# A change to a kernel

A Trainium2 kernel in Tile for eight cores. Each change is traced through the code before it is run; then its result is given, and at the end why.

## The inputs

From the reference program:

~~~python
kernel_name = 'mk_adj_preln_d2_adj_512_aa432c'
def setup_float32(seed: int = 0):
    np.random.seed(seed)
    _w = jnp.asarray
    def _rec_inputs():
        import jax
        import jax.numpy as jnp
        _gk = jax.random.key(0)
        x = -0.0003929 + 0.9999 * jax.random.normal(jax.random.fold_in(_gk, 1), (32, 512, 512), jnp.float32)
        _w = (1.0 + jnp.arange(512, dtype=jnp.float32)) ** -0.5
        _w = _w / _w.mean()
        _pij = jnp.clip(0.03125 * _w[:, None] * _w[None, :], 0.0, 1.0)
        _a = jax.random.uniform(jax.random.fold_in(_gk, 2), (32, 512, 512)) < _pij
        _a = jnp.logical_or(_a, jnp.eye(512, dtype=bool))
        _af = _a.astype(jnp.float32)
        _af = _af * jax.random.uniform(jax.random.fold_in(_gk, 3), (32, 512, 512), jnp.float32, 0.05, 1)
        adj = _af
        _nm = jnp.ones((32, 512), dtype=bool)
        nodemask = jnp.where(_nm, 1.0, 0.0).astype(jnp.float32)
        return x, adj, nodemask
    x, adj, nodemask = _rec_inputs()
    def _L0_gnn_setup():
        import jax, jax.numpy as jnp
        import numpy as np
        EPS = 1e-06
        key = jax.random.key(0)
        k1, k2, k3 = jax.random.split(key, 3)
        B, N, F, O = (8, 4096, 512, 512)
        x = jax.random.normal(k1, (B, N, F), dtype=jnp.float32)
        adj = jax.random.uniform(k2, (B, N, N), dtype=jnp.float32)
        W = jax.random.normal(k3, (O, 2 * F), dtype=jnp.float32) * (1.0 / np.sqrt(2 * F))
        return {'x': x, 'adj': adj, 'W': W}
    _L0_gnn_all = _L0_gnn_setup()
    _L0_gnn_in = {k: v for k, v in _L0_gnn_all.items() if k in ('W', )}
    del _L0_gnn_all
    def _L1_gnn_setup():
        import jax, jax.numpy as jnp
        import numpy as np
        B, N, IN_DIM, ATT_DIM = (2, 8192, 512, 512)
        key = jax.random.key(0)
        k1, k2, k3, k4 = jax.random.split(key, 4)
        X = jax.random.normal(k1, (B, N, IN_DIM), dtype=jnp.float32)
        adj = jax.random.uniform(k2, (B, N, N), dtype=jnp.float32)
        mask = jnp.ones((B, N), dtype=jnp.float32)
        Wqk = jax.random.normal(k3, (IN_DIM, 2 * ATT_DIM), dtype=jnp.float32) / np.sqrt(IN_DIM)
        Wv = jax.random.normal(k4, (IN_DIM, IN_DIM), dtype=jnp.float32) / np.sqrt(IN_DIM)
        return {'X': X, 'adj': adj, 'mask': mask, 'Wqk': Wqk, 'Wv': Wv}
    _L1_gnn_all = _L1_gnn_setup()
    _L1_gnn_in = {k: v for k, v in _L1_gnn_all.items() if k in ('Wqk', 'Wv', )}
    del _L1_gnn_all
    return {
        "x": x,
        "adj": adj,
        "nodemask": nodemask,
        "L0_gnn_W": _L0_gnn_in["W"],
        "L1_gnn_Wqk": _L1_gnn_in["Wqk"],
        "L1_gnn_Wv": _L1_gnn_in["Wv"],
    }
def setup_inputs():
    return {k: jnp.asarray(v).astype(jnp.bfloat16) for k, v in setup_float32(0).items()}
~~~

## The kernel

This version passes the check below.

~~~python
from concourse import bass, bass_isa, mybir
from concourse.masks import make_identity
from concourse.libnrt import PhysicalAddress, get_dma_mask_from_physical
from concourse.replica_groups import logical_to_physical_core_id
BF = mybir.dt.bfloat16
F32 = mybir.dt.float32
ACTF = mybir.ActivationFunctionType
ALU = mybir.AluOpType
NB = 4
C = 4
P = 128
N = 512
KB = 1024
ALL = ("core_a", "core_b", "hbm")
def input_shard_spec():
    return {
        "x": (ALL, None, None),
        "adj": (ALL, None, None),
        "nodemask": (ALL, None),
    }
def _sender_masks(arm):
    base = arm.logical - arm.logical % 8
    root = logical_to_physical_core_id(base)
    masks = [get_dma_mask_from_physical(logical_to_physical_core_id(base + r), root) for r in range(8)]
    return PhysicalAddress.from_phys(root), masks
def kernel(tc, ins, outs):
    from contextlib import ExitStack
    with ExitStack() as ctx:
        _kernel(ctx, tc, ins, outs[0])
def _kernel(ctx, tc, ins, out):
    nc = tc.nc
    x, adj, nodemask = ins["x"], ins["adj"], ins["nodemask"]
    w0, wqk, wv = ins["L0_gnn_W"], ins["L1_gnn_Wqk"], ins["L1_gnn_Wv"]
    inv_scale = float(N) ** -0.5
    const = ctx.enter_context(tc.sbuf_pool(name="const", bufs=1))
    keep = ctx.enter_context(tc.sbuf_pool(name="keep", bufs=1))
    big = ctx.enter_context(tc.sbuf_pool(name="big", bufs=1))
    sm = ctx.enter_context(tc.sbuf_pool(name="sm", bufs=2))
    psum = ctx.enter_context(tc.psum_pool(name="ps", bufs=8))
    pid = nc.sync.partition_id()
    is0 = pid == 0
    is0a = nc.scalar.partition_id() == 0
    Z = 56 * KB
    def early(shape, name, kb):
        return big.tile(shape, BF, name=name, offset=Z + kb * KB)
    w0t = early([P, 2 * C, N], "w0t", 0)
    wqt = early([P, C, N], "wqt", 8)
    wks = early([64, N], "wks", 12)
    wkt = early([P, C, 64], "wkt", 13)
    xs = [early([P, C, N], f"x{b}", 16 + 4 * b) for b in range(NB)]
    ats = [keep.tile([P, C, N], BF, name=f"at{b}") for b in range(NB)]
    x1s = [keep.tile([P, C, N], BF, name=f"x1_{b}") for b in range(NB)]
    h1s = [keep.tile([P, C, N], BF, name=f"h1_{b}") for b in range(NB)]
    h1ts = [keep.tile([P, C * C, P], BF, name=f"h1t{b}") for b in range(NB)]
    wvs = const.tile([P, C, N], BF, name="wvs")
    m = const.tile([P, 8, C * 64], BF, name="m")
    m_own = const.tile([P, C * 64], BF, name="m_own")
    maskr = const.tile([NB * C, P], BF, name="maskr")
    maskc = const.tile([P, NB * C], F32, name="maskc")
    smask = const.tile([P, NB * C], F32, name="smask")
    epsc = const.tile([P, 1], F32, name="epsc")
    nc.vector.memset(epsc[:], 1e-5)
    def dma_t(out_ap, in_ap):
        return nc.sync.dma_start_transpose(out=out_ap, in_=in_ap)
    def rows_of(t, b):
        return t[b].rearrange("(c p) f -> p c f", p=P)
    def load_x(b):
        return nc.sync.dma_start(out=xs[b][:], in_=rows_of(x, b))
    def load_adj(b):
        return nc.sync.dma_start(out=h1s[b][:], in_=rows_of(adj, b))
    for c, queue in enumerate([nc.sync, nc.scalar, nc.sync, nc.scalar]):
        queue.dma_start(out=xs[0][:, c, :], in_=rows_of(x, 0)[:, c, :])
    nc.scalar.dma_start(out=maskr[:], in_=nodemask[:, :].rearrange("b (c p) -> (b c) p", p=P))
    nc.scalar.preload_act_table_set("natural_log_exp_and_others")
    for d in (C, C + 2):
        dma_t(w0t[:, d : d + 2, :], w0[:, d * P : (d + 2) * P])
    dma_t(w0t[:, :C, :], w0[:, :N])
    load_x(1)
    load_adj(1)
    dma_t(ats[0][:], adj[0])
    load_x(2)
    load_adj(2)
    identb = const.tile([P, P], BF, name="identb")
    make_identity(nc, identb[:])
    ones = const.tile([P, 1], BF, name="ones")
    nc.vector.memset(ones[:], 1.0)
    onesf = const.tile([P, P], F32, name="onesf")
    nc.vector.memset(onesf[:], 1.0)
    warm = early([P, N], "warm", 14)
    nc.vector.memset(warm[:], 0.0)
    pw = psum.tile([P, N], F32, name="pw", tag="mm")
    for _ in range(8):
        nc.tensor.matmul(pw[:], warm[:, :P], warm[:], start=True, stop=True)
    def in_order(insts):
        for a, b in zip(insts, insts[1:]):
            tc.add_manual_dep(
                b.ins, a.ins.name,
                mybir.DependencyInfo(mybir.DependencyClass.NoSync, mybir.DependencyReason.DATA), reason="in_order",
            )
    def row_stats(src, mv, chunks, after=None, name=None):
        for c in chunks:
            st = sm.tile([P, 6], F32, name="st", bufs=4)
            bn = nc.vector.bn_stats(out=st[:], in_=src[:, c, :])
            if name:
                note(name, bn)
            if c == 0 and after is not None:
                in_order([after, bn])
            nc.vector.bn_aggr(out=mv[:, c, :], in_=st[:])
    def center_relu(src, mv, dst, c):
        return nc.vector.tensor_scalar(
            out=dst[:, c, :], in0=src[:, c, :], scalar1=mv[:, c, 0:1], scalar2=0.0, op0=ALU.subtract, op1=ALU.max
        )
    def inv_std(mv, rs):
        ln = nc.scalar.activation(rs, mv[:, :, 1], ACTF.Ln, bias=epsc[:])
        return ln, nc.scalar.activation(rs, rs, ACTF.Exp, scale=-0.5)
    steps = {}
    def note(name, inst):
        steps.setdefault(name, []).append(inst)
        return inst
    hts, rdegs, rs0s, rs1s = {}, {}, {}, {}
    def inv_deg(b, deg):
        rdeg = rdegs[b] = sm.tile([P, C], F32, name="rdeg", bufs=4)
        note(f"inv{b}", nc.vector.tensor_scalar(out=deg[:], in0=deg[:], scalar1=1e-6, scalar2=None, op0=ALU.max))
        note(f"inv{b}", nc.vector.reciprocal(rdeg[:], deg[:]))
    def first_g():
        h = early([P, C, N], "h0", 32)
        ht = hts[0] = early([P, C * C, P], "ht0", 40)
        g = gs[0] = early([P, C, N], "g0", 48)
        mv = sm.tile([P, C, 2], F32, name="mv", bufs=4)
        rs = rs0s[0] = const.tile([P, C], F32, name="rs0")
        stats, aggrs, relus, copies = [], [], [], []
        for k in range(C):
            st = sm.tile([P, 6], F32, name="st", bufs=4)
            stats.append(nc.vector.bn_stats(out=st[:], in_=xs[0][:, k, :]))
            aggrs.append(nc.vector.bn_aggr(out=mv[:, k, :], in_=st[:]))
            relus.append(center_relu(xs[0], mv, h, k))
            pt = psum.tile([P, N], BF, name="pt0", tag="mm")
            for f in range(C):
                nc.tensor.transpose(pt[:, f * P : (f + 1) * P], h[:, k, f * P : (f + 1) * P], identb[:])
            copies.append(
                nc.scalar.copy(ht[:, k * C : (k + 1) * C, :], pt[:].rearrange("p (a b) -> p a b", a=C))
            )
            if k:
                g_chunk_mm(ht, k - 1)
        g_chunk_mm(ht, C - 1)
        ln, _ = inv_std(mv[:], rs[:])
        in_order(copies + [ln])
        order = stats[:1]
        for k in range(C):
            order += [aggrs[k]] + stats[k + 1 : k + 2] + [relus[k]]
        in_order(order)
        outs0 = [g_chunk_out(g, i, rs) for i in range(C)]
        steps["g0"] = outs0
        return relus[-1]
    def prep0(b, dve_after=None):
        h = early([P, C, N], f"h{b}", 32 + 4 * (b % 2))
        ht = hts[b] = early([P, C * C, P], f"ht{b}", 40 + 4 * (b % 2))
        mv = sm.tile([P, C, 2], F32, name="mv", bufs=4)
        rs = sm.tile([P, C], F32, name="rs", bufs=4)
        deg = sm.tile([P, C], F32, name="deg", bufs=4)
        row_stats(xs[b], mv, range(C), dve_after)
        steps[f"std{b}"] = list(inv_std(mv[:], rs[:]))
        for c in range(C):
            a = h1s[b][:, c, :]
            note(f"deg{b}", nc.scalar.activation(a, a, ACTF.Copy, accum_out=deg[:, c : c + 1]))
        inv_deg(b, deg)
        note(f"inv{b}", nc.vector.tensor_mul(rs[:], rs[:], deg[:]))
        if b == 1:
            for c in range(C):
                center_relu(xs[b], mv, h, c)
                last = nc.vector.tensor_scalar_mul(h[:, c, :], h[:, c, :], rs[:, c : c + 1])
        else:
            nb = sm.tile([P, C], F32, name="nb", bufs=4)
            negated = nc.vector.scalar_tensor_tensor(
                out=nb[:], in0=mv[:, :, 0], scalar=-1.0, in1=rs[:], op0=ALU.mult, op1=ALU.mult
            )
            note(f"inv{b}", negated)
            for c in range(C):
                last = nc.scalar.activation(
                    h[:, c, :], xs[b][:, c, :], ACTF.Relu, bias=nb[:, c : c + 1], scale=rs[:, c : c + 1]
                )
                note(f"h{b}", last)
        half = C // 2
        first = dma_t(ht[:, : half * C, :], h[:, :half, :].rearrange("p c f -> p (c f)"))
        in_order([first, dma_t(ht[:, half * C :, :], h[:, half:, :].rearrange("p c f -> p (c f)"))])
        return last, first
    gs, pgs = {}, {}
    def g_chunk_mm(ht, i):
        pg = pgs[i] = psum.tile([P, N], F32, name="pg", tag="mm")
        for f in range(C):
            nc.tensor.matmul(pg[:], ht[:, i * C + f, :], w0t[:, C + f, :], start=f == 0, stop=f == C - 1)
    def g_chunk_out(g, i, scale):
        return nc.scalar.activation(g[:, i, :], pgs[i][:], ACTF.Copy, scale=scale[:, i : i + 1])
    def layer0_g(b):
        g = gs[b] = early([P, C, N], f"g{b}", 48 + 4 * (b % 2))
        for i in range(C):
            g_chunk_mm(hts[b], i)
            note(f"g{b}", g_chunk_out(g, i, rdegs[b]))
    def layer0_first():
        at, ht, g = ats[0], hts[0], gs[0]
        x1 = x1s[0]
        for i in range(C):
            po = psum.tile([P, N], F32, name="po", tag="mm")
            for f in range(C):
                nc.tensor.matmul(po[:], ht[:, i * C + f, :], w0t[:, f, :], start=f == 0, stop=f == C - 1)
            note("y0", nc.scalar.activation(x1[:, i, :], po[:], ACTF.Copy, scale=rs0s[0][:, i : i + 1]))
        pd = psum.tile([P, C], F32, name="pd", tag="mm")
        for i in range(C):
            for j in range(C):
                nc.tensor.matmul(
                    pd[:, i : i + 1], at[:, j, i * P : (i + 1) * P], ones[:], start=j == 0, stop=j == C - 1
                )
        deg = sm.tile([P, C], F32, name="deg", bufs=4)
        note("inv0", nc.vector.tensor_copy(deg[:], pd[:]))
        inv_deg(0, deg)
        for i in range(C):
            pa = psum.tile([P, N], F32, name="pa", tag="mm")
            for j in range(C):
                nc.tensor.matmul(
                    pa[:], at[:, j, i * P : (i + 1) * P], g[:, j, :], start=j == 0, stop=j == C - 1
                )
            y = sm.tile([P, N], BF, name="y")
            total = nc.vector.scalar_tensor_tensor(
                out=y[:], in0=pa[:], scalar=rdegs[0][:, i : i + 1], in1=x1[:, i, :], op0=ALU.mult, op1=ALU.add
            )
            note("sum0", total)
            note("sum0", nc.vector.tensor_scalar(out=x1[:, i, :], in0=y[:], scalar1=0.0, scalar2=None, op0=ALU.max))
            nc.gpsimd.tensor_add(x1[:, i, :], x1[:, i, :], xs[0][:, i, :])
    def layer0(b):
        at, ht, g = ats[b], hts[b], gs[b]
        for i in range(C):
            po = psum.tile([P, N], F32, name="po", tag="mm")
            for f in range(C):
                nc.tensor.matmul(po[:], ht[:, i * C + f, :], w0t[:, f, :], start=f == 0, stop=False)
            for j in range(C):
                nc.tensor.matmul(po[:], at[:, j, i * P : (i + 1) * P], g[:, j, :], start=False, stop=j == C - 1)
            y = sm.tile([P, N], BF, name="y")
            note(f"y{b}", nc.scalar.activation(y[:], po[:], ACTF.Relu, scale=rdegs[b][:, i : i + 1]))
            nc.vector.tensor_add(x1s[b][:, i, :], y[:], xs[b][:, i, :])
    def prep1(b, after=None):
        h1 = h1s[b]
        mv = sm.tile([P, C, 2], F32, name="mv", bufs=4)
        rs = rs1s[b] = const.tile([P, C], F32, name=f"rs1_{b}")
        mr = sm.tile([P, C], F32, name="mr", bufs=4)
        row_stats(x1s[b], mv, range(C), after, name=f"stats1_{b}")
        for c in range(C):
            note(f"center1_{b}", center_relu(x1s[b], mv, h1, c))
        inv_std(mv[:], rs[:])
        nc.vector.tensor_mul(mr[:], maskc[:, b * C : (b + 1) * C], rs[:])
        if b == NB - 1:
            return mr
        dma_t(h1ts[b][:], h1[:].rearrange("p c f -> p (c f)"))
        if b == NB - 2:
            share_m()
        for c in range(C):
            nc.gpsimd.tensor_scalar_mul(h1[:, c, :], h1[:, c, :], mr[:, c : c + 1])
    def prep1_last(mr):
        h1, h1t = h1s[NB - 1], h1ts[NB - 1]
        for c in range(C):
            pt = psum.tile([P, N], BF, name="pt0", tag="mm")
            for f in range(C):
                nc.tensor.transpose(pt[:, f * P : (f + 1) * P], h1[:, c, f * P : (f + 1) * P], identb[:])
            nc.scalar.copy(h1t[:, c * C : (c + 1) * C, :], pt[:].rearrange("p (a b) -> p a b", a=C))
            nc.vector.tensor_scalar_mul(h1[:, c, :], h1[:, c, :], mr[:, c : c + 1])
    def setup_wk():
        pk = psum.tile([P, C, 64], BF, name="pk", tag="mm")
        for d in range(C):
            nc.tensor.transpose(pk[:, d, :], wks[:, d * P : (d + 1) * P], identb[0:64, 0:64])
        nc.scalar.copy(wkt[:], pk[:])
    def setup_m():
        pq = psum.tile([P, C, 64], F32, name="pq", tag="mm")
        for f in range(C):
            for d in range(C):
                nc.tensor.matmul(
                    pq[:, f, :], wqt[:, d, f * P : (f + 1) * P], wkt[:, d, :], start=d == 0, stop=d == C - 1
                )
        nc.scalar.copy(m_own[:], pq[:].rearrange("p a b -> p (a b)"))
    def share_m():
        fence = const.tile([P, NB - 1], BF, name="fence")
        for b in range(NB - 1):
            last = nc.gpsimd.tensor_copy(fence[:, b : b + 1], h1ts[b][:, C * C - 1, P - 1 : P])
        groups = [list(range(8))]
        tc.hold_ready_signals(groups, last.ins)
        with tc.collective(replica_groups=groups, shared_outs=[m[:]], sems=1) as cc:
            (sem,) = cc.sems
            inc = cc.remote_dma_broadcast_einops(m[:], m_own[:], remote_sem=sem, repeat="R p f -> S p R f")
            cc.wait_inc(sem, 16, acquire=[m[:]])
    def setup_mask():
        pm = psum.tile([P, NB * C], BF, name="pm", tag="mm")
        nc.tensor.transpose(pm[:], maskr[:], identb[0 : NB * C, 0 : NB * C])
        nc.vector.tensor_copy(maskc[:], pm[:])
        nc.vector.tensor_scalar_mul(smask[:], maskc[:], inv_scale)
    sems_used = [0]
    def slots(ranks):
        return slice(ranks[0] - 1, ranks[-1], ranks.step)
    def send(cc, b, i, cols):
        o = os[b]
        if b < NB - 2:
            groups = [range(1, 8)]
        elif b == NB - 2:
            groups = [range(1, 4), range(4, 8)]
        else:
            groups = [range(1, 3), range(4, 6), range(3, 8, 4), range(6, 7)]
        sems = cc.sems[sems_used[0] : sems_used[0] + len(groups)]
        sem_first = sems_used[0] == 0
        sems_used[0] += len(groups)
        for arm in tc.SwitchCoreId([mybir.EngineType.Pool], n=128):
            root, masks = _sender_masks(arm)
            r = arm.logical % 8
            if r:
                sem = next(s for s, ranks in zip(sems, groups) if r in ranks)
                cc.remote_dma(
                    recv[b][:, r - 1, i, cols], o[:, i, cols], remote_sem=sem, pid=root.pnc, routing_id=root.rid,
                    dma_engine_mask=masks[r],
                )
            else:
                if sem_first:
                    cc.wait_entry_barrier(synchronizes=[])
                for sem, ranks in zip(sems, groups):
                    count = sum(masks[k].bit_count() for k in ranks)
                    cc.wait_inc(sem, count, acquire=[recv[b][:, slots(ranks), i, cols]])
        rows = slice(i * P, (i + 1) * P)
        nc.scalar.dma_start(out=out[b, rows, cols], in_=o[:, i, cols], cond=is0a)
        for ranks in groups:
            batches = slice(NB * ranks[0] + b, NB * ranks[-1] + b + 1, NB * ranks.step)
            nc.sync.dma_start(
                out=out[batches, rows, cols].rearrange("r p f -> p r f"),
                in_=recv[b][:, slots(ranks), i, cols],
                cond=is0,
            )
    os = {}
    def layer1(b, cc, held):
        x1, at, h1, h1t = x1s[b], ats[b], h1s[b], h1ts[b]
        nm = sm.tile([P, C], F32, name="sm_rs")
        nc.vector.tensor_mul(nm[:], smask[:, b * C : (b + 1) * C], rs1s[b][:])
        w = sm.tile([P, C], F32, name="w")
        for i in range(C):
            rows = slice(i * P, (i + 1) * P)
            pt = psum.tile([P, N], F32, name="pt1", tag="mm")
            for f in range(C):
                nc.tensor.matmul(
                    pt[:].rearrange("p (a b) -> p a b", a=8), h1t[:, i * C + f, :], m[:, :, f * 64 : (f + 1) * 64],
                    start=f == 0, stop=f == C - 1,
                )
            ts = sm.tile([P, N], F32, name="ts", tag="y0")
            nc.scalar.copy(ts[:], pt[:])
            pa = psum.tile([P, N], F32, name="pa1", tag="mm")
            for j in range(C):
                nc.tensor.matmul(pa[:], at[:, j, rows], h1[:, j, :], start=j == 0, stop=j == C - 1)
            junk = sm.tile([P, N], BF, name="junk", bufs=1)
            dot = nc.vector.scalar_tensor_tensor(
                out=junk[:], in0=ts[:], scalar=nm[:, i : i + 1], in1=pa[:], op0=ALU.mult, op1=ALU.mult,
                accum_out=w[:, i : i + 1],
            )
            note(f"dot{b}", dot)
        p = sm.tile([P, C], F32, name="p")
        o = os[b] = keep.tile([P, C, N], BF, name="o", bufs=2)
        chain = []
        class VPart:
            def __init__(self, i, cols=slice(0, N)):
                self.i, self.cols, self.width = i, cols, cols.stop - cols.start
            def matmuls(self, fs):
                if fs[0] == 0:
                    self.pv = psum.tile([P, N], F32, name="pv", tag="mm")
                i = self.i
                return [
                    nc.tensor.matmul(
                        self.pv[:, : self.width], h1t[:, i * C + f, :], wvs[:, f, self.cols],
                        start=f == 0, stop=f == C - 1,
                    )
                    for f in fs
                ]
            def finish(self, p):
                i, cols = self.i, self.cols
                inst = nc.vector.scalar_tensor_tensor(
                    out=o[:, i, cols], in0=self.pv[:, : self.width], scalar=p[:, i : i + 1], in1=x1[:, i, cols],
                    op0=ALU.mult, op1=ALU.add,
                )
                send(cc, b, i, cols)
                return note(f"out{b}", inst)
        every = range(C)
        parts = [VPart(i) for i in range(C)]
        rest = []
        if b < NB - 1:
            parts[C - 1] = VPart(C - 1, slice(0, N // 2))
            rest = [VPart(C - 1, slice(N // 2, N))]
        early_parts = (3, 2, 2, 2)[b]
        for part in (held or []) + parts[:early_parts]:
            chain += part.matmuls(every)
        e = sm.tile([P, C], F32, name="e")
        z = sm.tile([P, 2], F32, name="z")
        order = [steps[f"dot{b}"][-1]]
        tops = sm.tile([P, C], F32, name="tops")
        nc.gpsimd.partition_all_reduce(tops[:], w[:], P, bass_isa.ReduceOp.max)
        for part in held or []:
            order.append(part.finish(part.p))
        top = sm.tile([P, 1], F32, name="top")
        junk = sm.tile([P, C], F32, name="junkc")
        order.append(
            nc.vector.tensor_scalar(
                out=junk[:], in0=tops[:], scalar1=-1.0, scalar2=None, op0=ALU.mult, op1=ALU.min, accum_out=top[:]
            )
        )
        nc.scalar.activation(e[:], w[:], ACTF.Exp, bias=top[:], accum_out=z[:, 0:1])
        pz = psum.tile([P, 1], F32, name="pz", tag="mm")
        chain.append(nc.tensor.matmul(pz[:], onesf[:], z[:, 0:1], start=True, stop=True))
        for part in parts[early_parts:]:
            chain += part.matmuls(every)
        in_order(chain)
        order.append(nc.vector.reciprocal(z[:, 1:2], pz[:]))
        order.append(
            nc.vector.scalar_tensor_tensor(
                out=p[:], in0=e[:], scalar=z[:, 1:2], in1=rs1s[b][:], op0=ALU.mult, op1=ALU.mult
            )
        )
        in_order(order)
        for part in parts:
            part.finish(p)
        for part in rest:
            part.p = p
        return rest
    relu0_done = first_g()
    setup_mask()
    h1_done, h1_sent = prep0(1, dve_after=relu0_done)
    after_prep1 = tc.cur_priority
    chain = [h1_sent, dma_t(ats[1][:], adj[1]), load_x(3), load_adj(3), dma_t(ats[2][:], adj[2])]
    layer0_first()
    after_first = tc.cur_priority
    layer0_g(1)
    with tc.high_priority(offset=tc.cur_priority - after_prep1):
        _, h2_sent = prep0(2, dve_after=h1_done)
    layer0(1)
    chain += [
        h2_sent,
        dma_t(wqt[:], wqk[:, :N]),
        nc.sync.dma_start(out=wks[:], in_=wqk[bass.ds(pid * 64, 64), N:]),
        dma_t(ats[3][:], adj[3]),
        nc.sync.dma_start(out=wvs[:], in_=wv[:, :].rearrange("(c p) d -> p c d", p=P)),
    ]
    in_order(chain)
    layer0_g(2)
    prep1(0)
    with tc.high_priority(offset=tc.cur_priority - after_first):
        prep0(3)
    layer0(2)
    setup_wk()
    layer0_g(3)
    setup_m()
    prep1(1)
    prep1(2)
    layer0(3)
    g1, g2, h2, h3, y1, y2 = (steps[k] for k in ("g1", "g2", "h2", "h3", "y1", "y2"))
    in_order(
        steps["g0"] + steps["deg1"] + steps["std1"] + steps["y0"] + steps["deg2"] + steps["std2"] + [h2[0], g1[0], h2[1], g1[1], g1[2], g1[3], h2[2], h2[3]]
        + y1[:1] + steps["deg3"][:2] + y1[1:2] + steps["deg3"][2:] + steps["std3"] + y1[2:]
        + [h3[0], g2[0], h3[1], g2[1], g2[2], g2[3], h3[2], h3[3]] + y2
    )
    in_order([h1_done] + steps["inv0"] + steps["inv2"] + steps["sum0"] + steps["stats1_0"])
    recv = [big.tile([P, 7, C, N], BF, name=f"recv{b}", offset=28 * KB * b) for b in range(NB)]
    with tc.collective(
        replica_groups=[list(range(8))], shared_outs=[t[:] for t in recv], sems=36
    ) as cc:
        held = None
        for b in range(NB):
            held = layer1(b, cc, held)
            if b == 0:
                mr3 = prep1(3, steps["out0"][-1])
            if b == 1:
                dot, st = steps["dot1"], steps["stats1_3"]
                centers, outs1 = steps["center1_3"], steps["out1"]
                in_order(
                    [dot[0], st[0], st[1], dot[1], st[2], st[3], dot[2]] + centers[:2] + [dot[3]]
                )
                in_order([outs1[0], centers[2], centers[3], outs1[1]])
                prep1_last(mr3)
~~~

## The check

Each version is built for the chip and then run in the instruction-level simulator with its race detector on. The run must end, and the outputs must be finite and agree with the reference within bounds. A version can fail by a data race, a semaphore race, a deadlock, NaN or inf, wrong values, a read of memory that it has not written, or a refusal by the build. The simulator fills memory that was never written with NaN and refuses most reads of bytes that still belong to an earlier tile. Tile gives a tile its slot at its first write; tiles of one tag take their slots in the order in which the code first writes them, while other ready work may be reordered; a deadlock over slots is found when the kernel is built.

## Change 1, to the kernel above

~~~diff
--- before.py
+++ after.py
@@ -295,9 +295,10 @@
         return slice(ranks[0] - 1, ranks[-1], ranks.step)
     def send(cc, b, i, cols):
         o = os[b]
-        if b < NB - 2:
+        first = i == 0 and cols.start == 0
+        if b < NB - 2 and not (b == 0 and first):
             groups = [range(1, 8)]
-        elif b == NB - 2:
+        elif b == 0 or b == NB - 2 and not first:
             groups = [range(1, 4), range(4, 8)]
         else:
             groups = [range(1, 3), range(4, 6), range(3, 8, 4), range(6, 7)]
@@ -381,12 +382,15 @@
         every = range(C)
         parts = [VPart(i) for i in range(C)]
         rest = []
+        halves = slice(0, N // 2), slice(N // 2, N)
         if b < NB - 1:
-            parts[C - 1] = VPart(C - 1, slice(0, N // 2))
-            rest = [VPart(C - 1, slice(N // 2, N))]
-        early_parts = (3, 2, 2, 2)[b]
-        for part in (held or []) + parts[:early_parts]:
+            parts[C - 1] = VPart(C - 1, halves[0])
+            rest = [VPart(C - 1, halves[1])]
+        else:
+            parts[:1] = [VPart(0, cols) for cols in halves]
+        for part in (held or []) + parts:
             chain += part.matmuls(every)
+        early = (12, 10, 10, 15)[b]
         e = sm.tile([P, C], F32, name="e")
         z = sm.tile([P, 2], F32, name="z")
         order = [steps[f"dot{b}"][-1]]
@@ -403,9 +407,7 @@
         )
         nc.scalar.activation(e[:], w[:], ACTF.Exp, bias=top[:], accum_out=z[:, 0:1])
         pz = psum.tile([P, 1], F32, name="pz", tag="mm")
-        chain.append(nc.tensor.matmul(pz[:], onesf[:], z[:, 0:1], start=True, stop=True))
-        for part in parts[early_parts:]:
-            chain += part.matmuls(every)
+        chain.insert(early, nc.tensor.matmul(pz[:], onesf[:], z[:, 0:1], start=True, stop=True))
         in_order(chain)
         order.append(nc.vector.reciprocal(z[:, 1:2], pz[:]))
         order.append(
@@ -458,7 +460,7 @@
     in_order([h1_done] + steps["inv0"] + steps["inv2"] + steps["sum0"] + steps["stats1_0"])
     recv = [big.tile([P, 7, C, N], BF, name=f"recv{b}", offset=28 * KB * b) for b in range(NB)]
     with tc.collective(
-        replica_groups=[list(range(8))], shared_outs=[t[:] for t in recv], sems=36
+        replica_groups=[list(range(8))], shared_outs=[t[:] for t in recv], sems=43
     ) as cc:
         held = None
         for b in range(NB):
~~~

### Trace

1. The diff, in order.
 - `send`: `first` is new. The very first piece of batch 0 gets two groups, the first piece of batch 2 gets four, and other pieces keep their counts. This touches semaphore indices, `recv` slots and store slices.
 - `parts`: `halves` is named, and batch 3 splits part 0 into two column halves. This touches `pv` tiles, `o` columns and sends.
 - The V matmuls: all parts' `matmuls(every)` are now written before `pz`. The local `early = (12, 10, 10, 15)[b]` replaces `early_parts`. This touches the PSUM tag `mm`.
 - `chain.insert(early, nc.tensor.matmul(pz[:], ...))` replaces the append and the later loop. It touches the manual order and the first writes of tag `mm`.
 - `sems=36` becomes `sems=43`.

2. Does 43 match the sends?
 - Batch 0 has parts 0, 1, 2, half of 3, and the held half. `first` holds only for `i == 0`, so this is 2+1+1+1+1 = 6.
 - Batch 1 has five sends of one group, 5.
 - Batch 2: the first send fails `b == 0 or b == NB - 2 and not first` and takes four groups, and four more take two, so 12.
 - Batch 3 has two halves and parts 1, 2, 3, five sends of four groups, 20. Both halves of part 0 fall to `else`, whatever `first` says.
 - 6+5+12+20 = 43. No index runs off the end and no semaphore serves two pieces.

3. Do the groups cover the ranks once each?
 - `range(1, 4), range(4, 8)` covers 1 to 7. The slots are `slice(0, 3, 1)` and `slice(3, 7, 1)`.
 - The four-way set is {1,2}, {4,5}, {3,7}, {6}, with slots 0-1, 3-4, `slice(2, 7, 4)` = 2 and 6, and 5.
 - For batch 0 the DRAM batches are `slice(4, 13, 4)` = 4, 8, 12 for ranks 1 to 3. Three slots meet three batches.
 - Each wait counts the mask bits of exactly its own ranks, on its own semaphore: `count = sum(masks[k].bit_count() for k in ranks)`. Sender and receiver pick from the same `zip(sems, groups)`.
 - The first send still has `sem_first` true, so the barrier precedes both of its waits.

4. Does the local `early` hide a function that `layer1` needs? Inside `layer1` and `VPart` no call `early(...)` appears. The outer calls in `first_g`, `prep0` and `layer0_g` resolve in `_kernel`. The name is harmless.

5. Are the halves of batch 3 well formed? `parts[:1] = [VPart(0, cols) for cols in halves]` gives five parts. Each writes `self.pv[:, :256]` from `wvs[:, f, cols]`, with 256 fp32 columns in a 2 KiB bank, and `finish` reads the same 256 columns. `o[:, 0, 0:256]` and `o[:, 0, 256:512]` are both written before their sends. All bytes are covered.

6. Where does `pz` land in the chain?
 - Batch 0: no held part. Parts 0, 1, 2 and half 3 give 16 matmuls. Index 12 is after part 2, so the next entry is half 3's `f = 0` matmul.
 - Batch 1: held 4, part 0 to 8, and index 10 is after two matmuls of part 1. Part 2 and half 3 come wholly after.
 - Batch 2: the same as batch 1.
 - Batch 3: held 4, half 0 to 8, half 1 to 12, and index 15 is after three matmuls of part 1. Parts 2 and 3 come after.
 - Splitting an accumulation group around `pz` is harmless in itself: `pz` is another tile, hence another bank, and by the Trainium skill's PSUM page a `first_mm` clears bits only in its own 2 KiB bank.

7. Is the chain order compatible with how tag `mm` hands out its slots? The code writes, in batch 0, `pv` of parts 0, 1, 2, then `pv` of half 3 (inside `for part in (held or []) + parts`), and only then `pz`. All are `tag="mm"`. Tiles of one tag are first written in code order, so half 3's first matmul must precede the `pz` matmul.
 - `in_order(chain)` pairs neighbours: the entry after `pz` gets a dependency on `pz`. In batch 0 that entry is half 3's `f = 0` matmul, the first write of its `pv`.
 - So half 3's first write waits for `pz` by the manual edge, and `pz` waits for half 3's first write by the order of the tag. That is a cycle.

8. Can a free slot break it? Tag `mm` has 8 slots. Batch 0 has at most four `pv` plus `pz` from this section, with `pt1` and `pa1` releasable once the copies and dots are done. Free slots may well exist, but the rule concerns the order of first writes, not the count. The cycle stays even with all eight free.

9. Did the earlier form have this conflict? There `matmuls` of `parts[early_parts:]` was called after the `pz` matmul, so `pz` was written third or fourth in code and the chain ran in that same sequence. The call order and the chain agreed. The new form moves only the chain position, by `insert`, and leaves the creation late.

10. Are backward edges themselves refused? The list with `h2[0], g1[0]` already makes `g1[0]` depend on `h2[0]`, although `layer0_g(1)` is written before `prep0(2)`. Those are ScalarE writes to fixed-offset `early` tiles, whose first-write order within a pooled tag is not reversed. A backward edge is thus accepted, and only the tag's sequence makes this one circular.

11. Other batches repeat the conflict. In batch 1 part 2's first matmul stands after `pz` in the chain but before it in code; batch 3 does the same with parts 2 and 3. Only part 1, opened before `pz` in both orders, is free of it.

12. Would the data be sound if the cycle were absent? `pz` reads `z[:, 0:1]` after the `Exp` activation, which needs `top`, `tops` and `w`; none of these needs a `pv` of the same batch. The held part's `finish` needs its own matmuls, which come first in the chain. `p` is made before any `part.finish(p)`. No further fault shows.

13. Weighing: semaphores, slices and columns agree exactly. The one fault is the contradiction between `chain.insert(early, ...)` and the first-write order of tag `mm`, met in batch 0 on every schedule while the kernel is built. The forecast is a deadlock over slots reported by the build. The remaining doubt is whether the order within the tag yields to a manual edge when slots are free.

Verdict before the run: it deadlocks (chance of passing: 23 in 100).

### Result

The version deadlocked.

~~~text
concourse.bass_interp.DeadlockException: Deadlock detected!
Core 0, ins I-868, InstMatmult from kernel.py::368 deadlocked waiting for instruction I-881, InstMatmult from kernel.py::410 to start in instruction I-868
Core 0, ins I-869, InstMatmult from kernel.py::368 deadlocked waiting for instruction I-868, InstMatmult from kernel.py::368 to start in instruction I-869
Core 0, ins I-870, InstMatmult from kernel.py::368 deadlocked waiting for instruction I-869, InstMatmult from kernel.py::368 to start in instruction I-870
Core 0, ins I-881, InstMatmult from kernel.py::410 deadlocked waiting for instruction I-868, InstMatmult from kernel.py::368 to start in instruction I-881
Core 0, ins I-882, InstReciprocal from kernel.py::412 deadlocked waiting for instruction I-881, InstMatmult from kernel.py::410 to complete in instruction I-882
Core 0, ins I-882, InstReciprocal from kernel.py::412 deadlocked waiting for instruction I-868, InstMatmult from kernel.py::368 to start in instruction I-882
Core 0, ins I-883, InstTensorScalarPtr from kernel.py::414 deadlocked waiting for instruction I-882, InstReciprocal from kernel.py::412 to complete in instruction I-883
Core 0, ins I-884, InstTensorScalarPtr from kernel.py::376 deadlocked waiting for instruction I-883, InstTensorScalarPtr from kernel.py::414 to complete in instruction I-884
Core 0, ins I-885, BassTileSwitchBlock from kernel.py::308 deadlocked waiting for instruction I-884, InstTensorSc
~~~

## Trying a fix

Step 7 found it. I-881 is line 410's pz matmul; I-868, from line 368, is likely the last half part's first write. Each waits for the other's start. I-882, I-883, I-884 follow; the cut I-885 line likely does too. Creation must be split at the same index as the chain.

~~~diff
--- before.py
+++ after.py
@@ -389,7 +389,8 @@
         else:
             parts[:1] = [VPart(0, cols) for cols in halves]
-        for part in (held or []) + parts:
-            chain += part.matmuls(every)
+        pending = [(part, f) for part in (held or []) + parts for f in every]
         early = (12, 10, 10, 15)[b]
+        for part, f in pending[:early]:
+            chain += part.matmuls([f])
         e = sm.tile([P, C], F32, name="e")
         z = sm.tile([P, 2], F32, name="z")
@@ -408,5 +409,7 @@
         nc.scalar.activation(e[:], w[:], ACTF.Exp, bias=top[:], accum_out=z[:, 0:1])
         pz = psum.tile([P, 1], F32, name="pz", tag="mm")
-        chain.insert(early, nc.tensor.matmul(pz[:], onesf[:], z[:, 0:1], start=True, stop=True))
+        chain.append(nc.tensor.matmul(pz[:], onesf[:], z[:, 0:1], start=True, stop=True))
+        for part, f in pending[early:]:
+            chain += part.matmuls([f])
         in_order(chain)
         order.append(nc.vector.reciprocal(z[:, 1:2], pz[:]))
~~~

Code order and chain order now agree in every batch, so no first write in tag mm precedes pz in one order and follows it in the other. The held part still has all four matmuls before its finish. At most six pv tiles and pz are live, within eight slots. Part 1 is split around pz, in its own bank. The 43 semaphores remain matched; a hidden fault in the new groups is the smaller risk. Chance of passing: 88 in 100.

The patched version passed the check.

The pass confirms that splitting the code order at `early` removes the cycle. It cures the fault for the check; the patched version was not run on a chip. It adds no manual order: `chain` holds the sequence that the change asked for, with indices 12, 10, 10 and 15, and no part of the change is given up. The printed part of the cut I-885 line already names I-884 as what it waits for, so that this line follows too is read and not guessed. Part 1 is split around `pz` only in batches 1 to 3; in batch 0 index 12 falls between two parts.

## Why change 1 failed

The rule that decides is in the check's text: tiles of one tag are first written in the order in which the code writes them. A manual edge that asks for the reverse closes a cycle, even with slots free.

Before the change, `parts[early_parts:]` was written after `pz` both in the code and in `chain`, so the two orders could not differ.

On a chip. The build stops while the instructions are being ordered, so no program exists and nothing reaches a chip.

The trace in hindsight. Step 7 decided it, and named the right cause and the right pair. The message names no batch and no tag; batch 0 is likely, because only there is the entry next after `pz` itself a first write.

Step 5 is false if "Each" means all five parts: only the two halves of part 0 write `self.pv[:, :256]`, and parts 1 to 3 write all 512 columns.

Step 9 is false in "third or fourth": with `(3, 2, 2, 2)` and one held part in batches 1 to 3, `pz` followed three `pv` tiles in each batch, so it was always fourth. Its last sentence is false too: in batch 0 `pz` keeps index 12 of the chain, and what moved there is the code order, because half 3's matmuls are now written before `pz`. The chain index changes only in the other batches, from 12 to 10 or 15.

Step 11 is false in "Only part 1": the held part and part 0 in batches 1 and 2, and the held part and both halves of part 0 in batch 3, also open before `pz` in both orders.

The doubt in step 13, whether the order of the tag yields to a manual edge when slots are free, is settled: it did not yield. The patched version keeps the count of 43 and passed, so no second fault that the check finds was hidden behind the first.

To carry over. When a change moves an instruction within a list passed to manual ordering, or moves it in the code while the list keeps its place, compare that list with the code order of the first writes of every pool tag it touches. If the list puts the first writes of two tiles of one tag in the reverse of their code order, it closes a cycle.
